# A change to a kernel

A Trainium2 kernel in Tile for eight cores. Each change is traced through the code before it is run; then its result is given, and at the end why.

## The inputs

From the reference program:

~~~python
kernel_name = 'mk_rec_standalone_d1_rec_r8_5ce131'
_drawn_inputs = setup_float32
def setup_float32(seed: int=0):
    np.random.seed(seed)
    _w = jnp.asarray
    def _rec_inputs():
        import jax
        import jax.numpy as jnp
        _rk = jax.random.key(0)
        r_inputs = -0.00171016 + 1.00035 * jax.random.normal(jax.random.fold_in(_rk, 1), (512, 40, 32), jnp.float32)
        return r_inputs
    r_inputs = _rec_inputs()
    def _L0_rec_setup():
        import jax, jax.numpy as jnp
        import numpy as np
        B, F0, K = (256, 40, 32)
        CIN_SIZE = [200, 200]
        def _cin(inputs, params):
            Bb, F0_, Kk = inputs.shape
            res = inputs
            outs = []
            for wq, wk, wv, cw in params:
                x0_wk = inputs * wk
                x0_wv = inputs * wv
                xi_wq = res * wq
                phi = jnp.einsum('bfk,bgk->bkfg', x0_wk, xi_wq)
                alpha = jax.nn.softmax(phi, axis=2)
                x = alpha * jnp.transpose(x0_wv, (0, 2, 1))[:, :, :, None]
                x = x.reshape(Bb, Kk, -1)
                out = jnp.einsum('bkc,cj->bjk', x, cw[0])
                outs.append(out)
                res = out
            cat = jnp.concatenate(outs, axis=1)
            return cat.sum(axis=-1)
        key = jax.random.key(0)
        ks = jax.random.split(key, 1 + 4 * len(CIN_SIZE))
        field_num = [F0] + CIN_SIZE
        d = {'inputs': jax.random.normal(ks[0], (B, F0, K), dtype=jnp.float32)}
        for i in range(len(CIN_SIZE)):
            d[f'wq{i}'] = jax.random.normal(ks[1 + 4 * i], (1, field_num[i], K), dtype=jnp.float32) * 0.05
            d[f'wk{i}'] = jax.random.normal(ks[2 + 4 * i], (1, F0, K), dtype=jnp.float32) * 0.05
            d[f'wv{i}'] = jax.random.normal(ks[3 + 4 * i], (1, F0, K), dtype=jnp.float32) * 0.05
            lim = (6.0 / (F0 * field_num[i] + field_num[i + 1])) ** 0.5
            d[f'cw{i}'] = jax.random.uniform(ks[4 + 4 * i], (1, F0 * field_num[i], field_num[i + 1]), minval=-lim, maxval=lim, dtype=jnp.float32)
        return d
    _L0_rec_all = _L0_rec_setup()
    _L0_rec_in = {k: v for k, v in _L0_rec_all.items() if k in ('wq0', 'wk0', 'wv0', 'cw0', 'wq1', 'wk1', 'wv1', 'cw1')}
    del _L0_rec_all
    return {'r_inputs': r_inputs, 'L0_rec_wq0': _L0_rec_in['wq0'], 'L0_rec_wk0': _L0_rec_in['wk0'], 'L0_rec_wv0': _L0_rec_in['wv0'], 'L0_rec_cw0': _L0_rec_in['cw0'], 'L0_rec_wq1': _L0_rec_in['wq1'], 'L0_rec_wk1': _L0_rec_in['wk1'], 'L0_rec_wv1': _L0_rec_in['wv1'], 'L0_rec_cw1': _L0_rec_in['cw1']}
def setup_float32(seed=0):
    import zlib
    import numpy as np
    out = dict(_drawn_inputs(seed))
    spreads = {}
    factors = {'L0_rec_wq0': 8.0, 'L0_rec_wk0': 8.0, 'L0_rec_wq1': 64.0, 'L0_rec_wk1': 64.0}
    for name, (base, spread) in spreads.items():
        noise = np.random.default_rng([zlib.crc32(name.encode()), seed]).standard_normal(out[name].shape)
        drawn = base * np.exp(spread * noise) if base else spread * noise
        out[name] = jnp.asarray(drawn.astype(out[name].dtype))
    for name, factor in factors.items():
        out[name] = (out[name] * factor).astype(out[name].dtype)
    return out
def setup_inputs():
    return {k: jnp.asarray(v).astype(jnp.bfloat16) for k, v in setup_float32(0).items()}
~~~

## The kernel

This version passes the check below. Parts that the changes do not touch are left out, as marked.

~~~python
import numpy as np
import concourse.bass as bass
import concourse.tile as tile
from concourse import mybir
BF = mybir.dt.bfloat16
F32 = mybir.dt.float32
AF = mybir.ActivationFunctionType
OP = mybir.AluOpType
AX = mybir.AxisListType
def input_shard_spec():
    return {"r_inputs": (("core_a", "core_b", "hbm"), None, None)}
def _consts():
    p = np.arange(128)
    kk = np.arange(16)
    c32 = np.arange(32)
    c16 = np.arange(16)
    cols = {}
    cols["I"] = np.eye(128)
    cols["mkk"] = np.repeat((p[:, None] % 16 == kk[None, :]), 10, axis=1)
    cols["mk16"] = (p[:, None] % 16 == kk[None, :])
    cols["m8"] = (np.arange(40)[None, :] % 8 == p[:, None] // 16)
    cols["SA"] = (p[:, None] % 32 == p[None, :] % 32)
    cols["SB"] = (p[:, None] % 8 == p[None, :] % 8)
    cols["SC"] = (p[:, None] % 8 == p[None, :] % 8) & (p[:, None] < 96)
    for u in range(2):
        cols[f"dK{u}"] = (c32[None, :] == u * 16 + p[:, None] % 16)
# ... lines 27 to 32 stand in the diff
        arrs.append(a.astype(np.float32))
        off += a.shape[1]
    tb = np.concatenate(arrs, axis=1)
    f = {}
    f["mfj"] = (p[:, None] // 32 == np.arange(4)[None, :])
    f["sgn"] = np.where((p[:, None] // 16) % 2 == 1, -1.0, 1.0)
    f["sC"] = (p[:, None] % 32 == c16[None, :])
    fn, fa, off = {}, [], 0
    for n, a in f.items():
        fn[n] = (off, a.shape[1])
        fa.append(a.astype(np.float32))
        off += a.shape[1]
    return names, tb, fn, np.concatenate(fa, axis=1)
def kernel(tc, ins, outs):
# ... lines 47 to 49 left out
    V, S, T, G = nc.vector, nc.scalar, nc.tensor, nc.gpsimd
    Q = nc.sync
    x = ins["r_inputs"]
    out = outs[0]
    cn, ctab, fn, ftab = _consts()
    ctab_d = nc.inline_tensor(ctab.astype(ml_dtypes.bfloat16), name="ctab")
    ftab_d = nc.inline_tensor(ftab, name="ftab")
    def v(t, off, *dims, p0=0, pn=None):
        base = t[:]
        ps, pc = base.ap[0]
        pn = pc - p0 if pn is None else pn
        return bass.AP(base.tensor, base.offset + p0 * ps + off, [[ps, pn]] + [list(q) for q in dims])
    def d(t, off, *dims):
        base = t[:]
        return bass.AP(base.tensor, base.offset + off, [list(q) for q in dims])
    with contextlib.ExitStack() as es:
        P = lambda name, bufs, **kw: es.enter_context(tc.tile_pool(name=name, bufs=bufs, **kw))
        cp = P("cp", 1)
        hp = P("hp", 2)
        qp = P("qp", 2)
        ep = P("ep", 1)
        dp = P("dp", 1, space=bass.MemoryType.DRAM)
        big = P("big", 3, space=bass.MemoryType.PSUM)
        pa = P("pa", 1, space=bass.MemoryType.PSUM)
        pb = P("pb", 1, space=bass.MemoryType.PSUM)
        def bankA():
# ... lines 76 to 81 stand in the diff
        S.preload_act_table_set("natural_log_exp_and_others")
        ct = cp.tile([128, ctab.shape[1]], BF, name="ct")
        ft = cp.tile([128, ftab.shape[1]], F32, name="ft")
# ... lines 85 to 90 stand in the diff
        def CB(n, *dims):
            a = C(n)
            return bass.AP(a.tensor, a.offset, [list(a.ap[0])] + [list(q) for q in dims])
        def F(n, j=0, w=1):
# ... lines 95 to 110 stand in the diff
        cw1b = cp.tile([80, 20, 200], BF, name="cw1b")
        vsel = [cp.tile([128, 8, 192], BF, name=f"vsel{i}") for i in range(2)]
        dB = cp.tile([128, 32 * 160], BF, name="dB")
        qn = cp.tile([128, 32, 40], BF, name="qn")
        qbb = cp.tile([128, 32, 4, 8], BF, name="qbb")
        mine = cp.tile([128, 400], BF, name="mine")
        C0 = (0, 3, 6, 7)
        cw0 = ins["L0_rec_cw0"]
        cw1 = ins["L0_rec_cw1"]
        G.memset(cw0b[96:128, :, :], 0.0)
# ... lines 121 to 126 left out
        Bd = dp.tile([8, 40, 200], BF, name="Bd")
        G.dma_start(out=d(Bd, 0, [200, 40], [8000, 8], [1, 200]), in_=d(cw0, 6400, [8000, 40], [200, 8], [1, 200]))
        for c in range(4):
            o, n = (0, 600) if c < 3 else (400, 200)
            G.dma_start(out=v(cw0b, o, [1, n], p0=32 * c, pn=32),
                        in_=d(Bd, C0[c] * 200 + o, [2000, 4], [8000, 8], [1, n]))
        Vd = dp.tile([4, 4, 40, 128], BF, name="Vd")
        Wd = dp.tile([4, 4, 4, 4, 384], BF, name="Wd")
        Qd = [dp.tile([8, 128, 200], BF, name=f"Qd{h}") for h in range(4)]
        Rd = [dp.tile([128, 200], BF, name=f"Rd{q}") for q in range(16)]
# ... lines 137 to 164 stand in the diff
            wqp = bankA()
            for gh in range(2):
                for kh in range(2):
                    T.matmul(wqp[:, kh * 200 + gh * 100:kh * 200 + gh * 100 + 100], lhsT=v(wqd, (gh * 2 + kh) * 128, [1, 128]),
                             rhs=C("I", 0, 100)[:, 0:100], start=True, stop=True)
            wq1r = cp.tile([128, 400], BF, name="wq1r")
            V.tensor_copy(wq1r[:], wqp[:, 0:400])
            wt["wq1r"] = wq1r
        st = {}
        def vload(h0, n):
            for h in range(h0, h0 + n):
                vn = hp.tile([80, 2, 16, 8], BF, name="vn")
                V.tensor_tensor(v(vn, 0, [128, 2], [1, 8], [8, 16]), v(xn, h * 256, [16, 2], [32, 8], [1, 16]),
                                v(wn, 64, [16, 2], [0, 8], [1, 16]), OP.mult)
                Q.dma_start(out=d(Vd, h * 20480, [128, 80], [10240, 2], [1, 128]), in_=vn[:])
            for c in range(4):
                Q.dma_start(out=d(Wd, c * 24576 + h0 * 1536, [384, n * 4], [6144, 4], [1, 384]),
                            in_=d(Vd, h0 * 20480 + C0[c] * 128, [5120, n * 4], [1280, 4], [1, 384]))
        def vread(h):
            vxa = hp.tile([128, 4, 10, 128], BF, name="vxa", bufs=1)
            for i in range(4):
                Q.dma_start(out=v(vxa, i * 1280, [1, 1280]), in_=d(Vd, h * 20480 + i * 5120, [1280, 4], [0, 32], [1, 1280]))
            vxb = hp.tile([128, 4, 384], BF, name="vxb", bufs=1)
# ... lines 188 to 196 stand in the diff
                    kh, b2 = divmod(i, 2)
                    T.matmul(xi[32 * i:32 * i + 32, g * 40:g * 40 + 40], lhsT=v(xd, (g * 2 + kh) * 128, [1, 32]),
                             rhs=C("I", 0, 80)[:, b2 * 40:b2 * 40 + 40], start=True, stop=True, skip_group_check=True)
            xr = hp.tile([128, 32, 40], BF, name="xr", bufs=4)
            q0 = hp.tile([128, 32, 40], BF, name="q0", bufs=1)
            a0s = hp.tile([128, 8, 40], BF, name="a0s", bufs=1)
            a1d = hp.tile([128, 8, 40, 2], BF, name="a1d", bufs=4)
            def amake(l):
                tmp = hp.tile([128, 8, 40], F32, name="atmp", bufs=1)
                V.tensor_tensor(tmp[:], v(xi, 0, [40, 8], [1, 40]), v(wks, l * 40, [0, 8], [1, 40]), OP.mult)
# ... lines 207 to 215 left out
            for u in range(2):
                L = big.tile([128, 2, 512], F32, name="big")
                for w in range(16):
                    g, i = divmod(u * 16 + w, 4)
                    kh, b2 = divmod(i, 2)
# ... lines 221 to 227 left out
            for i in range(4):
                for fj in range(4):
                    T.matmul(ab[32 * fj:32 * fj + 32, i * 80:i * 80 + 80], lhsT=C("I")[:, 32 * i:32 * i + 32],
                             rhs=v(a0s, fj * 10, [40, 8], [1, 10]), start=True, stop=True, skip_group_check=True)
            aB = hp.tile([128, 8, 4, 10], BF, name="aB", bufs=1)
            V.tensor_copy(v(aB, 0, [10, 4], [40, 8], [1, 10]), v(ab, 0, [80, 4], [10, 8], [1, 10]))
            st["xr", h], st["a1d", h] = xr, a1d
            st["e0", h] = (ep.tile([128, 4, 10, 128], BF, name="e0a", bufs=2), ep.tile([128, 4, 3, 128], BF, name="e0b", bufs=2))
            for hh in range(2):
                V.tensor_tensor(v(dB, hh * 2560, [160, 16], [10, 16], [1, 10]), v(aB, hh * 160, [10, 16], [0, 16], [1, 10]),
                                CB("mkk", [0, 16], [10, 16], [1, 10]), OP.mult)
                V.tensor_scalar(v(qn, hh * 640, [1, 640]), v(q0, hh * 640, [1, 640]), 0.0, None, OP.max)
# ... lines 240 to 248 stand in the diff
            if u < 4:
                i = u
                for j in range(2):
                    for w in range(2):
                        blk = (hh * 4 + j * 2 + w) * 4 + i
                        for fj in range(4):
                            T.matmul(v(L, j * 512 + w, [32, 10], [2, 16], p0=32 * fj, pn=32),
                                     lhsT=v(qn, blk * 40, [1, 32], p0=32 * fj, pn=32),
                                     rhs=v(dB, blk * 160, [1, 10], [10, 16], p0=32 * fj, pn=32),
                                     start=True, stop=True, skip_group_check=True)
                S.activation(v(e0a, i * 1280 + hh * 4, [2, 2], [8, 160], [1, 2]), v(L, 0, [512, 2], [2, 160], [1, 2]), AF.Exp)
            else:
                for i in range(4):
                    for g in range(4):
                        blk = (hh * 4 + g) * 4 + i
                        for c in range(4):
                            T.matmul(v(L, i * 256 + g, [64, 3], [4, 16], p0=32 * c, pn=32), lhsT=v(qbb, blk * 32, [1, 32]),
                                     rhs=v(dB, blk * 160 + C0[c], [1, 3], [10, 16]), start=True, stop=True, skip_group_check=True)
                S.activation(v(e0b, hh * 4, [384, 4], [8, 48], [1, 4]), v(L, 0, [256, 4], [4, 48], [1, 4]), AF.Exp)
# ... lines 268 to 331 stand in the diff
                T.matmul(pp[32 * h:32 * h + 16, 0:200], lhsT=C(f"sb{i % 2}"), rhs=o0[:, i, :], start=(i == 0), stop=(i == 3))
            V.tensor_copy(mine[32 * h:32 * h + 16, 0:200], pp[32 * h:32 * h + 16, 0:200])
        def l1pre(q):
            h, ql = divmod(q, 4)
            a1d, xr = st["a1d", h], st["xr", h]
            d1 = qp.tile([128, 2, 40, 16], BF, name="d1")
            V.tensor_tensor(v(d1, 0, [16, 80], [2, 8], [1, 2]), v(a1d, ql * 160, [2, 80], [0, 8], [1, 2]),
# ... lines 339 to 362 stand in the diff
            for f5 in range(5):
                for b2 in range(2):
                    for t in range(4):
                        T.matmul(sp[32 * t:32 * t + 32, 0:200], lhsT=C(f"dK{b2}"),
                                 rhs=v(e1, (t * 2 + b2) * 1000 + f5 * 200, [1, 200]),
                                 start=(f5 == 0 and b2 == 0), stop=(f5 == 4 and b2 == 1), skip_group_check=True)
            st["sp", q] = sp
        def l1r(q):
            sp = st["sp", q]
            S.activation(sp[:, 0:200], sp[:, 0:200], AF.Ln)
            r1 = qp.tile([128, 200], BF, name="r1")
            S.activation(r1[:], sp[:, 0:200], AF.Exp, scale=-1.0)
            Q.dma_start(out=d(Rd[q], 0, [200, 8], [1600, 16], [1, 200]), in_=r1[:])
            rr = qp.tile([128, 8, 200], BF, name="rr")
            Q.dma_start(out=v(rr, 0, [1, 1600]), in_=d(Rd[q], 0, [0, 8], [1600, 16], [1, 1600]))
            st["rr", q] = rr
        def l1norm(q):
            h, ql = divmod(q, 4)
            e1, rr, vs = st["e1", q], st["rr", q], vsel[q % 2]
            V.tensor_tensor(v(vs, 0, [192, 8], [40, 5], [1, 8]), v(st["xr", h], ql * 320, [40, 8], [8, 5], [1, 8]),
                            v(wt["wv1m"], 0, [40, 8], [8, 5], [1, 8]), OP.mult)
            for t in range(4):
                V.tensor_tensor(v(e1, t * 2000, [1000, 2], [200, 5], [1, 200]), v(e1, t * 2000, [1000, 2], [200, 5], [1, 200]),
                                v(rr, t * 400, [200, 2], [0, 5], [1, 200]), OP.mult)
        def l1k(q):
            h, ql = divmod(q, 4)
            e1, vs = st["e1", q], vsel[q % 2]
            kp = pa.tile([128, 512], F32, name="pa")
            for f5 in range(4):
                for kh in range(2):
                    for b in range(4):
                        blk = b // 2 * 4 + kh * 2 + b % 2
                        T.matmul(kp[32 * b:32 * b + 32, 0:200], lhsT=v(vs, blk * 192 + f5 * 32, [1, 32]),
                                 rhs=v(e1, blk * 1000 + f5 * 200, [1, 200]),
                                 start=(f5 == 0 and kh == 0), stop=(f5 == 3 and kh == 1), skip_group_check=True)
            for kh in range(2):
                for b in range(4):
                    blk = b // 2 * 4 + kh * 2 + b % 2
                    T.matmul(kp[32 * b:32 * b + 32, 200:400], lhsT=v(vs, blk * 192 + 160, [1, 32]),
                             rhs=v(e1, blk * 1000 + 800, [1, 200]),
                             start=(kh == 0), stop=(kh == 1), skip_group_check=True)
            xs = qp.tile([128, 2, 200], BF, name="xs")
# ... lines 405 to 416 stand in the diff
            seq = [[("a", c) for c in range(50) if c % 4 == i] + [("b", c) for c in range(20) if c % 4 == i] for i in range(4)]
            for n in range(max(len(s) for s in seq)):
                for i in range(4):
                    if n >= len(seq[i]):
                        continue
                    ty, c = seq[i][n]
                    if ty == "a":
                        lhsT, rhs = v(xa, c, [50, 16]), cw1a[:, c, :]
                    else:
# ... lines 426 to 526 stand in the diff
~~~

## The check

Each version is built for the chip and then run in the instruction-level simulator with its race detector on. The run must end, and the outputs must be finite and agree with the reference within bounds. A version can fail by a data race, a semaphore race, a deadlock, NaN or inf, wrong values, a read of memory that it has not written, or a refusal by the build. The simulator fills memory that was never written with NaN and refuses most reads of bytes that still belong to an earlier tile. Tile gives a tile its slot at its first write; tiles of one tag take their slots in the order in which the code first writes them, while other ready work may be reordered; a deadlock over slots is found when the kernel is built.

## Change 1, to the kernel above

~~~diff
--- before.py
+++ after.py
@@ -27,6 +27,10 @@
     for b2 in range(2):
         cols[f"sb{b2}"] = (c16[None, :] == (p[:, None] % 8) * 2 + b2)
     cols["Z"] = np.zeros((128, 32))
+    for g in range(8):
+        cols[f"Q{g}"] = (p[:, None] == c32[None, :] % 16 * 8 + g) * np.where(c32 >= 16, -1.0, 1.0)[None, :]
+    for b in range(4):
+        cols[f"R{b}"] = (p[:, None] % 64 // 16 == b) & (p[:, None] % 16 == p[None, :] % 16)
     names, arrs, off = {}, [], 0
     for n, a in cols.items():
         names[n] = (off, a.shape[1])
@@ -76,6 +80,8 @@
             return pa.tile([128, 512], F32, name="pa")
         def bankB():
             return pb.tile([128, 512], F32, name="pb")
+        def bankL2():
+            return big.tile([128, 2, 512], F32, name="big")
         def bankL():
             t = big.tile([128, 2, 512], F32, name="big")
             return t[:, 0, :]
@@ -85,6 +91,7 @@
         xn = cp.tile([80, 32, 32], BF, name="xn")
         wn = cp.tile([80, 5, 32], BF, name="wn")
         wqn = cp.tile([100, 2, 32], BF, name="wqn")
+        NC1 = cn["SA"][0]
         def C(n, p0=0, pn=128):
             o, w = cn[n]
             return ct[p0:p0 + pn, o:o + w]
@@ -95,16 +102,15 @@
             o, _ = fn[n]
             return ft[:, o + j:o + j + w]
         Q.dma_start(out=xn[:, 0:8, :], in_=d(x, 0, [32, 80], [2560, 8], [1, 32]))
-        S.dma_start(out=ct[:], in_=ctab_d[:])
-        Q.dma_start(out=wn[0:40, 0, :], in_=ins["L0_rec_wk0"][0, :, :])
-        S.dma_start(out=wn[0:40, 1, :], in_=ins["L0_rec_wq0"][0, :, :])
-        Q.dma_start(out=ft[:], in_=ftab_d[:])
-        S.dma_start(out=wn[0:40, 3, :], in_=ins["L0_rec_wk1"][0, :, :])
-        Q.dma_start(out=wn[0:40, 2, :], in_=ins["L0_rec_wv0"][0, :, :])
-        S.dma_start(out=wn[0:40, 4, :], in_=ins["L0_rec_wv1"][0, :, :])
+        S.dma_start(out=wn[0:40, 0, :], in_=ins["L0_rec_wk0"][0, :, :])
+        Q.dma_start(out=ct[:, 0:NC1], in_=ctab_d[:, 0:NC1])
+        S.dma_start(out=ft[:], in_=ftab_d[:])
+        Q.dma_start(out=wn[0:40, 1, :], in_=ins["L0_rec_wq0"][0, :, :])
+        S.dma_start(out=wn[0:40, 2, :], in_=ins["L0_rec_wv0"][0, :, :])
         Q.dma_start(out=wn[40:80, 2, :], in_=ins["L0_rec_wv0"][0, :, :])
         S.dma_start(out=wqn[:], in_=d(ins["L0_rec_wq1"], 0, [32, 100], [3200, 2], [1, 32]))
-        Q.dma_start(out=xn[:, 8:32, :], in_=d(x, 16 * 1280, [32, 80], [2560, 24], [1, 32]))
+        S.dma_start(out=wn[0:40, 3, :], in_=ins["L0_rec_wk1"][0, :, :])
+        S.dma_start(out=wn[0:40, 4, :], in_=ins["L0_rec_wv1"][0, :, :])
         cw0a = cp.tile([128, 10, 200], BF, name="cw0a")
         cw0b = cp.tile([128, 3, 200], BF, name="cw0b")
         cw1a = cp.tile([128, 50, 200], BF, name="cw1a")
@@ -137,28 +143,40 @@
         Xd = [dp.tile([16, 64, 200], BF, name=f"Xd{h}") for h in range(4)]
         wt = {}
         def weights0():
-            wd = hp.tile([40, 4, 2, 8, 16], BF, name="wd", tag="xd", bufs=1)
+            wd = hp.tile([40, 2, 2, 8, 16], BF, name="wd", bufs=1)
             V.tensor_copy(v(wd, 0, [128, 4], [16, 8], [1, 16]), v(wn, 0, [16, 4], [0, 8], [1, 16], pn=40))
-            V.tensor_copy(v(wd, 512, [128, 4], [16, 8], [1, 16]), v(wn, 96, [16, 4], [0, 8], [1, 16], pn=40))
             wis = bankA()
-            for wi, w in enumerate((0, 2)):
-                for i in range(4):
-                    kh, b2 = divmod(i, 2)
-                    T.matmul(wis[32 * i:32 * i + 32, wi * 40:wi * 40 + 40], lhsT=v(wd, (w * 2 + kh) * 128, [1, 32]),
-                             rhs=C("I", 0, 40)[:, 0:40], start=True, stop=True, skip_group_check=True)
+            for i in range(4):
+                kh, b2 = divmod(i, 2)
+                T.matmul(wis[32 * i:32 * i + 32, 0:40], lhsT=v(wd, kh * 128, [1, 32]),
+                         rhs=C("I", 0, 40)[:, 0:40], start=True, stop=True, skip_group_check=True)
             wks = cp.tile([128, 2, 40], F32, name="wks")
-            V.tensor_scalar(wks[:], v(wis, 0, [40, 2], [1, 40]), F("sgn"), None, OP.mult)
+            V.tensor_scalar(wks[:, 0, :], wis[:, 0:40], F("sgn"), None, OP.mult)
             wps = bankB()
-            for w in (1, 3):
-                for kh in range(2):
-                    T.matmul(wps[:, (w * 2 + kh) * 40:(w * 2 + kh) * 40 + 40], lhsT=v(wd, (w * 2 + kh) * 128, [1, 128]),
-                             rhs=C("I", 0, 40)[:, 0:40], start=True, stop=True)
+            for kh in range(2):
+                T.matmul(wps[:, kh * 40:kh * 40 + 40], lhsT=v(wd, (2 + kh) * 128, [1, 128]),
+                         rhs=C("I", 0, 40)[:, 0:40], start=True, stop=True)
             wq0s = cp.tile([128, 2, 2, 40], BF, name="wq0s")
-            V.tensor_scalar(wq0s[:], v(wps, 80, [40, 2], [0, 2], [1, 40]), F("sgn"), None, OP.mult)
+            V.tensor_scalar(wq0s[:], v(wps, 0, [40, 2], [0, 2], [1, 40]), F("sgn"), None, OP.mult)
+            wt.update(wks=wks, wq0s=wq0s)
+        def weights2():
+            wks = wt["wks"]
+            wd = hp.tile([40, 2, 2, 8, 16], BF, name="wd", bufs=1)
+            V.tensor_copy(v(wd, 0, [128, 4], [16, 8], [1, 16]), v(wn, 96, [16, 4], [0, 8], [1, 16], pn=40))
+            wis = bankB()
+            for i in range(4):
+                kh, b2 = divmod(i, 2)
+                T.matmul(wis[32 * i:32 * i + 32, 0:40], lhsT=v(wd, kh * 128, [1, 32]),
+                         rhs=C("I", 0, 40)[:, 0:40], start=True, stop=True, skip_group_check=True)
+            V.tensor_scalar(wks[:, 1, :], wis[:, 0:40], F("sgn"), None, OP.mult)
+            wps = bankB()
+            for kh in range(2):
+                T.matmul(wps[:, kh * 40:kh * 40 + 40], lhsT=v(wd, (2 + kh) * 128, [1, 128]),
+                         rhs=C("I", 0, 40)[:, 0:40], start=True, stop=True)
             wv1m = cp.tile([128, 2, 2, 2, 40], BF, name="wv1m")
             for g in range(2):
-                V.tensor_tensor(wv1m[:, g], v(wps, 240, [40, 2], [0, 2], [1, 40]), CB("m8", [0, 2], [0, 2], [1, 40]), OP.mult)
-            wt.update(wks=wks, wq0s=wq0s, wv1m=wv1m)
+                V.tensor_tensor(wv1m[:, g], v(wps, 0, [40, 2], [0, 2], [1, 40]), CB("m8", [0, 2], [0, 2], [1, 40]), OP.mult)
+            wt.update(wv1m=wv1m)
         def weights1():
             wqd = hp.tile([100, 2, 2, 16, 8], BF, name="wqd", tag="xd", bufs=1)
             V.tensor_copy(v(wqd, 0, [128, 4], [8, 16], [1, 8]), v(wqn, 0, [16, 4], [1, 16], [0, 8]))
@@ -188,9 +206,11 @@
             Q.dma_start(out=v(vxb, 0, [1, 1536]), in_=d(Wd, h * 1536, [6144, 16], [0, 8], [1, 1536]))
             st["vx", h] = vxa, vxb
         def prep(h, first=False, steady=False):
-            wks, wq0s = wt["wks"], wt["wq0s"]
             xd = hp.tile([80, 8, 2, 8, 16], BF, name="xd", tag="xd", bufs=1)
             V.tensor_copy(v(xd, 0, [128, 16], [16, 8], [1, 16]), v(xn, h * 256, [16, 16], [0, 8], [1, 16]))
+            if first:
+                yield
+            wks, wq0s = wt["wks"], wt["wq0s"]
             xi = bankB() if steady else bankA()
             for g in range(8):
                 for i in range(4):
@@ -240,9 +260,9 @@
                 for fj in range(4):
                     V.tensor_scalar(v(qbb, hh * 512 + fj * 8, [32, 16], [1, 8]), v(q0, hh * 640 + 32, [40, 16], [1, 8]),
                                     F("mfj", fj), 0.0, OP.mult, OP.max)
+            yield
             if first:
                 amake(1)
-            yield
         def l0unit(h, hh, u):
             e0a, e0b = st["e0", h]
             L = big.tile([128, 2, 512], F32, name="big")
@@ -268,64 +288,102 @@
         def l0rest(h, first=False):
             e0a, e0b = st["e0", h]
             vxa, vxb = st["vx", h]
-            wq1r = wt["wq1r"]
-            bk = bankL if first else bankB
             r0 = hp.tile([128, 2, 512], BF, name="r0", bufs=1)
-            for ty in range(2):
-                sp = bk() if ty else bankB()
-                nf = 10 if ty == 0 else 3
-                for f in range(nf):
-                    m = C("SA") if ty == 0 else C("SC" if f < 2 else "SB")
-                    src = v(e0a, f * 128, [1280, 4], [1, 128]) if ty == 0 else v(e0b, f * 128, [384, 4], [1, 128])
-                    T.matmul(v(sp, 0, [1, 512]), lhsT=m, rhs=src, start=(f == 0), stop=(f == nf - 1), skip_group_check=True)
-                    if f in (2, 5) and ty == 0:
-                        yield
-                yield
-                S.activation(v(sp, 0, [1, 512]), v(sp, 0, [1, 512]), AF.Ln)
-                S.activation(r0[:, ty, :], v(sp, 0, [1, 512]), AF.Exp, scale=-1.0)
             def norm(i):
                 V.tensor_tensor(e0a[:, i], e0a[:, i], v(r0, i * 128, [0, 10], [1, 128]), OP.mult)
                 V.tensor_tensor(e0a[:, i], e0a[:, i], vxa[:, i], OP.mult)
+            def normb():
+                V.tensor_tensor(e0b[:], e0b[:], v(r0, 512, [128, 4], [0, 3], [1, 128]), OP.mult)
+                V.tensor_tensor(e0b[:], e0b[:], v(vxb, 0, [384, 4], [1, 384]), OP.mult)
+            def inv(sp, o, n):
+                S.activation(v(sp, 0, [1, n]), v(sp, 0, [1, n]), AF.Ln)
+                S.activation(v(r0, o, [1, n]), v(sp, 0, [1, n]), AF.Exp, scale=-1.0)
+            def sumb(sp):
+                for f in range(3):
+                    T.matmul(v(sp, 0, [1, 512]), lhsT=C("SC" if f < 2 else "SB"), rhs=v(e0b, f * 128, [384, 4], [1, 128]),
+                             start=(f == 0), stop=(f == 2), skip_group_check=True)
             o0 = hp.tile([128, 4, 200], BF, name="o0", bufs=1)
             qs = hp.tile([128, 4, 2, 200], BF, name="qs", bufs=1)
             Os = {}
-            def contract(i, n0, n1):
-                i2, w = divmod(i, 2)
-                if n0 == 0 and w == 0:
-                    Os[i2] = bk() if i2 else bankB()
-                O = Os[i2]
-                for n in range(n0, n1):
+            def contract(n0, n1):
+                for nn in range(n0, n1):
+                    i, n = divmod(nn, 13)
+                    i2, w = divmod(i, 2)
+                    if n == 0 and w == 0:
+                        Os[i2] = bankL() if i2 and first else bankB()
+                    O = Os[i2]
                     l, r = (e0a[:, i, n, :], cw0a[:, n, :]) if n < 10 else (e0b[:, i, n - 10, :], cw0b[:, n - 10, :])
                     T.matmul(v(O, w * 200, [1, 200]), lhsT=l, rhs=r, start=(n == 0), stop=(n == 12), skip_group_check=True)
-                if n1 == 13 and w == 1:
-                    V.tensor_copy(o0[:, 2 * i2:2 * i2 + 2, :], v(O, 0, [200, 2], [1, 200]))
-                    qq = hp.tile([128, 2, 200], BF, name="qq", bufs=1)
-                    V.tensor_tensor(qq[:], o0[:, 2 * i2:2 * i2 + 2, :], v(wq1r, i2 * 200, [0, 2], [1, 200]), OP.mult)
-                    V.tensor_scalar(v(qs, i2 * 800, [400, 2], [1, 200]), qq[:], 0.0, None, OP.max)
-                    V.tensor_scalar(v(qs, i2 * 800 + 200, [400, 2], [1, 200]), qq[:], -1.0, 0.0, OP.mult, OP.max)
-                    Q.dma_start(out=d(Qd[h], i2 * 102400, [200, 128], [25600, 4], [1, 200]), in_=v(qs, i2 * 800, [200, 4], [1, 200]))
-                    Q.dma_start(out=v(st["q1", h], 0, [1, 1600], p0=64 * i2, pn=64), in_=d(Qd[h], i2 * 102400, [1600, 64], [1, 1600]))
-            st["q1", h] = hp.tile([128, 8, 200], BF, name="q1")
-            norm(0)
-            V.tensor_tensor(e0b[:], e0b[:], v(r0, 512, [128, 4], [0, 3], [1, 128]), OP.mult)
-            yield
-            V.tensor_tensor(e0b[:], e0b[:], v(vxb, 0, [384, 4], [1, 384]), OP.mult)
-            norm(1)
-            yield
-            norm(2)
-            contract(0, 0, 7)
-            yield
-            contract(0, 7, 13)
-            yield
-            norm(3)
-            contract(1, 0, 7)
-            yield
-            contract(1, 7, 13)
-            yield
-            for i in (2, 3):
-                contract(i, 0, 7)
-                yield
-                contract(i, 7, 13)
+                    if n == 12 and w == 1:
+                        V.tensor_copy(o0[:, 2 * i2:2 * i2 + 2, :], v(O, 0, [200, 2], [1, 200]))
+                        qq = hp.tile([128, 2, 200], BF, name="qq", bufs=2)
+                        V.tensor_tensor(qq[:], o0[:, 2 * i2:2 * i2 + 2, :], v(wq1r, i2 * 200, [0, 2], [1, 200]), OP.mult)
+                        if first:
+                            Os["q", i2] = qq
+                            continue
+                        V.tensor_scalar(v(qs, i2 * 800, [400, 2], [1, 200]), qq[:], 0.0, None, OP.max)
+                        V.tensor_scalar(v(qs, i2 * 800 + 200, [400, 2], [1, 200]), qq[:], -1.0, 0.0, OP.mult, OP.max)
+                        Q.dma_start(out=d(Qd[h], i2 * 102400, [200, 128], [25600, 4], [1, 200]), in_=v(qs, i2 * 800, [200, 4], [1, 200]))
+                        Q.dma_start(out=v(q1, 0, [1, 1600], p0=64 * i2, pn=64), in_=d(Qd[h], i2 * 102400, [1600, 64], [1, 1600]))
+            st["q1", h] = q1 = hp.tile([128, 8, 200], BF, name="q1")
+            if first:
+                us = [(h, hh, u) for u in range(5) for hh in range(2)]
+                for u in us[:4]:
+                    l0unit(*u)
+                for i in range(4):
+                    sp = (bankA, bankB)[i % 2]()
+                    for f in range(10):
+                        T.matmul(sp[:, 0:128], lhsT=C("SA"), rhs=e0a[:, i, f, :], start=(f == 0), stop=(f == 9))
+                    inv(sp, i * 128, 128)
+                    norm(i)
+                    if i < 3:
+                        for u in us[4 + 2 * i:6 + 2 * i]:
+                            l0unit(*u)
+                sp = bankA()
+                sumb(sp)
+                inv(sp, 512, 512)
+                normb()
+                weights1()
+                wq1r = wt["wq1r"]
+                contract(0, 52)
+                for gp in range(2):
+                    L = bankL2()
+                    for g4 in range(4):
+                        for i in range(4):
+                            T.matmul(L[32 * i:32 * i + 32, g4 // 2, g4 % 2 * 200:g4 % 2 * 200 + 200], lhsT=C(f"Q{gp * 4 + g4}"),
+                                     rhs=Os["q", i // 2][:, i % 2, :], start=True, stop=True, skip_group_check=True)
+                    S.activation(v(q1, gp * 800, [400, 2], [1, 400]), v(L, 0, [512, 2], [1, 400]), AF.Relu)
+                yield
+            else:
+                wq1r = wt["wq1r"]
+                sp = bankB()
+                for f in range(10):
+                    T.matmul(sp[:], lhsT=C("SA"), rhs=v(e0a, f * 128, [1280, 4], [1, 128]), start=(f == 0), stop=(f == 9))
+                    if f in (2, 5):
+                        yield
+                yield
+                inv(sp, 0, 512)
+                norm(0)
+                sp = bankB()
+                sumb(sp)
+                yield
+                inv(sp, 512, 512)
+                norm(1)
+                normb()
+                yield "idle"
+                norm(2)
+                contract(0, 9)
+                yield
+                contract(9, 18)
+                yield
+                norm(3)
+                contract(18, 26)
+                yield
+                contract(26, 35)
+                yield
+                contract(35, 44)
+                yield
+                contract(44, 52)
                 yield
             pp = bankB()
             for i in range(4):
@@ -339,24 +397,75 @@
                             CB("mk16", [0, 80], [2, 8], [1, 2]), OP.mult)
             st["d1", q] = d1
             st["e1", q] = ep.tile([128, 2, 4, 5, 200], BF, name="e1", bufs=3)
-        def l1pair(q, n):
+        def l1pair(q, n, gs=None):
             h, ql = divmod(q, 4)
             q1, d1, e1 = st["q1", h], st["d1", q], st["e1", q]
             def lmm(o, g, i, f5):
                 T.matmul(o, lhsT=v(d1, g * 640 + f5 * 128, [1, 128], p0=32 * i, pn=32),
                          rhs=v(q1, (ql * 2 + g) * 200, [1, 200], p0=32 * i, pn=32), start=True, stop=True, skip_group_check=True)
-            Ls = [big.tile([128, 2, 512], F32, name="big") for _ in range(2)]
-            for f in range(2):
+            Ls = [bankL2() for _ in range(2)]
+            for f in range(2 if gs is None else 1):
                 for i in range(4):
-                    g, f5 = (n // 2, n % 2 * 2 + f) if n < 4 else (f, 4)
+                    g, f5 = (n // 2, n % 2 * 2 + f) if n < 4 else (f if gs is None else gs, 4)
                     lmm(Ls[i // 2][:, i % 2, f * 200:f * 200 + 200], g, i, f5)
             for j in range(2):
                 if n < 4:
                     S.activation(v(e1, n // 2 * 4000 + j * 2000 + n % 2 * 400, [1000, 2], [1, 400]),
                                  v(Ls[j], 0, [512, 2], [1, 400]), AF.Exp)
-                else:
+                elif gs is None:
                     S.activation(v(e1, j * 2000 + 800, [1000, 2], [4000, 2], [1, 200]),
                                  v(Ls[j], 0, [512, 2], [200, 2], [1, 200]), AF.Exp)
+                else:
+                    S.activation(v(e1, gs * 4000 + j * 2000 + 800, [1000, 2], [1, 200]),
+                                 v(Ls[j], 0, [512, 2], [1, 200]), AF.Exp)
+        def tailS(g):
+            e1 = st["e1", 15]
+            sp = (bankA, bankB)[g]()
+            for f5 in range(5):
+                for b2 in range(2):
+                    for t in (2 * g, 2 * g + 1):
+                        T.matmul(sp[32 * t:32 * t + 32, 0:200], lhsT=C(f"dK{b2}"),
+                                 rhs=v(e1, (t * 2 + b2) * 1000 + f5 * 200, [1, 200]),
+                                 start=(f5 == 0 and b2 == 0), stop=(f5 == 4 and b2 == 1), skip_group_check=True)
+            st["tsp", g] = sp
+        def tailR(g):
+            sp = st["tsp", g]
+            S.activation(sp[64 * g:64 * g + 64, 0:200], sp[64 * g:64 * g + 64, 0:200], AF.Ln)
+            if g == 0:
+                st["tr1"] = qp.tile([128, 200], BF, name="r1")
+                st["trr"] = qp.tile([128, 8, 200], BF, name="rr")
+            r1, rr = st["tr1"], st["trr"]
+            S.activation(r1[64 * g:64 * g + 64, :], sp[64 * g:64 * g + 64, 0:200], AF.Exp, scale=-1.0)
+            L = bankL2()
+            for b in range(4):
+                T.matmul(L[:, b // 2, b % 2 * 200:b % 2 * 200 + 200], lhsT=C(f"R{b}", 64 * g, 64), rhs=r1[64 * g:64 * g + 64, :],
+                         start=True, stop=True, skip_group_check=True)
+            S.copy(v(rr, g * 800, [400, 2], [1, 400]), v(L, 0, [512, 2], [1, 400]))
+        def tailN(g):
+            e1, rr = st["e1", 15], st["trr"]
+            for t in (2 * g, 2 * g + 1):
+                V.tensor_tensor(v(e1, t * 2000, [1000, 2], [200, 5], [1, 200]), v(e1, t * 2000, [1000, 2], [200, 5], [1, 200]),
+                                v(rr, t * 400, [200, 2], [0, 5], [1, 200]), OP.mult)
+        def tailK(g):
+            e1, vs = st["e1", 15], vsel[1]
+            xa, xb = st["xa"]
+            kp = (bankA, bankB)[g]()
+            for part in range(2):
+                fr = range(4) if part == 0 else (4,)
+                for kh in range(2):
+                    for f5 in fr:
+                        for b in (2 * g, 2 * g + 1):
+                            blk = b // 2 * 4 + kh * 2 + b % 2
+                            T.matmul(kp[32 * b:32 * b + 32, part * 200:part * 200 + 200],
+                                     lhsT=v(vs, blk * 192 + (160 if part else f5 * 32), [1, 32]),
+                                     rhs=v(e1, blk * 1000 + f5 * 200, [1, 200]),
+                                     start=(f5 == fr[0] and kh == 0), stop=(f5 == fr[-1] and kh == 1), skip_group_check=True)
+            xs = qp.tile([128, 2, 200], BF, name="xs")
+            V.tensor_copy(xs[64 * g:64 * g + 64], kp[64 * g:64 * g + 64, 0:400].rearrange("p (a b) -> p a b", a=2))
+            for b in (2 * g, 2 * g + 1):
+                eng = (Q, S)[b % 2]
+                eng.dma_start(out=v(xa, (12 + b) * 50, [1, 50]), in_=v(xs, 0, [50, 4], [1, 50], p0=32 * b, pn=32))
+                eng.dma_start(out=v(xb, (12 + b) * 20, [1, 20]), in_=v(xs, 200, [20, 10], [1, 20], p0=32 * b, pn=8))
         def l1S(q):
             e1 = st["e1", q]
             sp = pa.tile([128, 512], F32, name="pa")
@@ -405,12 +514,19 @@
             V.tensor_copy(xs[:], kp[:, 0:400].rearrange("p (a b) -> p a b", a=2))
             for a in range(2):
                 Q.dma_start(out=d(Xd[h], ql * 4 * 12800 + a * 6400, [12800, 4], [1, 6400]), in_=xs[:, a, :])
-        def fin(h):
+        def finload(h, nb):
             xa = hp.tile([128, 16, 50], BF, name="xa", bufs=1)
             xb = hp.tile([80, 16, 20], BF, name="xb", bufs=1)
-            Q.dma_start(out=v(xa, 0, [50, 16], [1, 50]), in_=d(Xd[h], 0, [50, 128], [12800, 16], [1, 50]))
-            Q.dma_start(out=v(xb, 0, [20, 16], [1, 20]), in_=d(Xd[h], 6400, [20, 80], [12800, 16], [1, 20]))
-            yield
+            Q.dma_start(out=v(xa, 0, [50, nb], [1, 50]), in_=d(Xd[h], 0, [50, 128], [12800, nb], [1, 50]))
+            Q.dma_start(out=v(xb, 0, [20, nb], [1, 20]), in_=d(Xd[h], 6400, [20, 80], [12800, nb], [1, 20]))
+            st["xa"] = xa, xb
+        def fin(h):
+            if h < 3:
+                finload(h, 16)
+                yield "idle"
+                yield "idle"
+                yield "idle"
+            xa, xb = st["xa"]
             fp = bankB()
             for i in range(4):
                 T.matmul(fp[32 * i:32 * i + 32, 0:200], lhsT=C("Z"), rhs=cw1a[:, 0, :], start=True, stop=False, skip_group_check=True)
@@ -426,101 +542,141 @@
                         lhsT, rhs = v(xb, c, [20, 16]), cw1b[:, c, :]
                     T.matmul(fp[32 * i:32 * i + 16, 0:200], lhsT=lhsT, rhs=rhs, start=False, stop=(n == len(seq[i]) - 1),
                              skip_group_check=True)
-                if n % 6 == 5:
+                if n in (8,):
                     yield
             yield
             fs = hp.tile([128, 200], F32, name="fs", bufs=1)
             V.tensor_copy(fs[:], fp[:, 0:200])
             f2 = bankB()
-            T.matmul(f2[32 * h:32 * h + 16, 0:200], lhsT=F("sC", 0, 16), rhs=fs[:], start=True, stop=True)
-            V.tensor_copy(mine[32 * h:32 * h + 16, 200:400], f2[32 * h:32 * h + 16, 0:200])
+            o = 32 * h if h < 3 else 0
+            T.matmul(f2[o:o + 16, 0:200], lhsT=F("sC", 0, 16), rhs=fs[:], start=True, stop=True)
+            if h < 3:
+                V.tensor_copy(mine[o:o + 16, 200:400], f2[o:o + 16, 0:200])
+            else:
+                V.tensor_copy(mine2[:], f2[0:16, 0:200])
         B = []
+        LU = {(0, 2): 1, (4, 4): 2, (8, 2): 3}
+        def warm(n=3):
+            t = bankB()
+            for _ in range(n):
+                T.matmul(t[:, 0:400], lhsT=C("I"), rhs=cw1a[:, 0:2, :], start=True, stop=True)
         def bstep():
             while B:
                 try:
-                    next(B[0])
+                    if next(B[0]) == "idle":
+                        warm()
                     return
                 except StopIteration:
                     B.pop(0)
+            warm()
         def run(g):
             for _ in g:
                 pass
         def units(h):
             return [(h, hh, u) for hh in range(2) for u in range(5)]
+        g0 = prep(0, True)
+        next(g0)
         weights0()
         vload(0, 1)
         vread(0)
-        run(prep(0, True))
-        for u in units(0):
-            l0unit(*u)
-        weights1()
+        Q.dma_start(out=ct[:, NC1:], in_=ctab_d[:, NC1:])
+        Q.dma_start(out=xn[:, 8:32, :], in_=d(x, 16 * 1280, [32, 80], [2560, 24], [1, 32]))
+        next(g0)
+        next(g0)
+        weights2()
+        run(g0)
         run(l0rest(0, True))
+        l1pre(0)
         run(prep(1))
-        for u in units(1):
-            l0unit(*u)
         vload(1, 3)
-        vread(1)
-        r1g = l0rest(1)
-        for _ in range(6):
-            next(r1g)
-        def late(h):
-            vread(h)
+        def after(h, g, load=False):
+            if load:
+                vread(h)
             while ("u", h) not in st:
-                yield
-            yield from l0rest(h)
-        def after(h, g):
-            while ("u", h) not in st:
-                yield
+                yield "idle"
             yield from g
         def loadw():
             for n in range(5):
                 G.dma_start(out=v(cw1a, n * 2000, [1, 2000]), in_=d(cw1, n * 2000, [10000, 128], [1, 2000]))
                 yield
             G.dma_start(out=v(cw1b, 0, [1, 4000]), in_=d(cw1, 32 * 40000, [4000, 80], [1, 4000]))
-        B.extend([prep(2, steady=True), r1g, after(2, prep(3, steady=True)), late(2), late(3), fin(0), fin(1)])
         lw = loadw()
+        next(lw)
+        def rest(h):
+            yield from l0rest(h)
+        mine2 = cp.tile([16, 200], BF, name="mine2")
+        for h in range(1, 4):
+            B.append(after(h, rest(h), True))
+            if h < 3:
+                B.append(prep(h + 1, steady=True))
+        B.extend([fin(0), fin(1)])
+        us = []
         with tc.manual_schedule(engines={mybir.EngineType.PE, mybir.EngineType.Activation}):
-            us = []
             for q in range(16):
-                l1pre(q)
-                if 3 <= q < 9:
+                if q:
+                    l1pre(q)
+                if 1 <= q < 7:
                     next(lw, None)
                 for s in range(5):
-                    l1pair(q, s)
+                    if q < 15:
+                        l1pair(q, s)
+                    elif s == 2:
+                        l1pair(q, 4, 0)
+                    else:
+                        l1pair(q, (0, 1, 0, 2, 3)[s])
                     if s == 0 and q > 0:
                         l1S(q - 1)
                         if q > 1:
                             l1norm(q - 2)
                     elif s == 3 and q > 1:
                         l1k(q - 2)
-                    else:
+                    elif q < 15:
                         bstep()
+                        if q in (1, 2, 3, 5, 6, 7, 9, 10, 11):
+                            bstep()
                     if s == 1 and q > 0:
                         l1r(q - 1)
+                    if q == 15 and s == 3:
+                        tailS(0)
                     if us:
                         for _ in range(2):
-                            st["u", us[0][0]] = len(us) == 1 or st.pop(("u", us[0][0]), 0)
-                            if len(us) > 1:
-                                st.pop(("u", us[0][0]))
+                            hu = us[0][0]
                             l0unit(*us.pop(0))
+                            if not us:
+                                st["u", hu] = True
                         bstep()
-                    if (q, s) in ((1, 0), (3, 4)):
-                        us = units(2 + q // 2)
-            l1S(15)
+                    if (q, s) in LU:
+                        us = units(LU[q, s])
+                    if (q, s) == (13, 4):
+                        B.append(fin(2))
             l1norm(14)
-            l1r(15)
+            l1pair(15, 4, 1)
+            tailR(0)
             l1k(14)
-            l1norm(15)
             while B:
                 bstep()
-            run(fin(2))
-            l1k(15)
+            finload(3, 12)
+            tailS(1)
+            V.tensor_tensor(v(vsel[1], 0, [192, 8], [40, 5], [1, 8]), v(st["xr", 3], 3 * 320, [40, 8], [8, 5], [1, 8]),
+                            v(wt["wv1m"], 0, [40, 8], [8, 5], [1, 8]), OP.mult)
+            tailN(0)
+            tailR(1)
+            tailN(1)
+            tailK(0)
+            tailK(1)
             run(fin(3))
+        every2 = hp.tile([16, 8, 200], BF, name="every2", tag="qs", bufs=1)
         every = hp.tile([128, 8, 400], BF, name="every", tag="vxa", bufs=1)
         with tc.collective(replica_groups=[list(range(8))], shared_outs=[every[:]], sems=1) as cc:
             (recv,) = cc.sems
             cc.remote_dma_broadcast_einops(every[:], mine[:], remote_sem=recv, repeat="R p f -> S p R f")
             cc.wait_inc(recv, 16, acquire=[every[:]])
+        with tc.collective(replica_groups=[list(range(8))], shared_outs=[every2[:]], sems=1) as cc:
+            (recv,) = cc.sems
+            cc.remote_dma_broadcast_einops(every2[:], mine2[:], remote_sem=recv, repeat="R p f -> S p R f")
+            cc.wait_inc(recv, 16, acquire=[every2[:]])
         for h in range(4):
-            nc.sync.dma_start(out=d(out, h * 16 * 400, [400, 16], [64 * 400, 8], [1, 400]),
-                              in_=v(every, 0, [400, 8], [1, 400], p0=32 * h, pn=16))
+            n = 400 if h < 3 else 200
+            Q.dma_start(out=d(out, h * 16 * 400, [400, 16], [64 * 400, 8], [1, n]),
+                        in_=v(every, 0, [400, 8], [1, n], p0=32 * h, pn=16))
+        Q.dma_start(out=d(out, 48 * 400 + 200, [400, 16], [64 * 400, 8], [1, 200]), in_=every2[:])
~~~

### Trace

1. Hunks in order.
- Constants: Q0..Q7 [128,32] and R0..R3 [128,128] are appended to `ct`.
- `bankL2` is a helper on tag big; `NC1` splits the `ct` load. Input DMAs are reordered, and `ct[:, NC1:]` and `xn[:, 8:32]` load later.
- `weights0` is split into `weights0` and `weights2`, with its own tag wd. `prep` gets an early yield, and `amake(1)` moves behind a yield.
- `l0rest`: the first call takes a new path (per-i sums, Q matmuls instead of the Qd trip); the steady path is regrouped.
- `l1pair` gains `gs`; tailS/R/N/K serve q=15 through tags pa, pb, big, r1, rr, xs, xa, xb.
- `fin` is split with `finload`; h=3 goes to `mine2`. `warm` writes tag pb.
- The driver has a new LU table and B list; a second collective uses `every2` on tag qs.

2. Constants and early loads. The columns before SA are I, mkk, mk16, m8. Before `ct[:, NC1:]` is issued, only `C("I")` is visibly read, in `weights0`. `prep(0)` and `vload(0, 1)` read xn 0:8. All five wn rows, ft and wqn still have a writer. Closed.

3. Weights. The wd copy gives four 128-element groups: wk0 kh0/kh1, wq0 kh0/kh1. `wps` is written at kh*40 and read at offset 0, where the old code used 80. `weights2` reads wn at 96 (rows 3, 4), and its `wps` read at 0 replaces 240. For the first prep, `xi` is in bankA and stays live until `amake(1)`; `weights2` takes only bankB, so no slot is wanted twice. Hidden yields in `prep` decide where the third `next(g0)` stops; those lines are left out, but `amake(1)` follows the last printed yield.

4. First `l0rest`. `us` runs (u0,hh0),(u0,hh1),(u1,..): four before the loop, then u2 after i=0, u3 after i=1, u4 after i=2. The sum for i needs u=i: i=2 uses units issued at i=0, i=3 those issued at i=1, and `sumb` follows u4. Banks alternate A, B, A, B, then A, then wqp in A after `inv` has read the sum.

5. Does the Q matmul reproduce the DRAM trip? The old path put p of tile i, sign s, at partition 64*i2 + 32w + 16s + p//8, slot p%8. The new column c selects p = (c%16)*8+g with sign -1 for c>=16, at partition 32i+c, slot gp*4+g4. These are the same places. Relu gives both halves. `qq` has bufs=2, so both halves stay live. Each bank holds 2×200 columns of separate start/stop matmuls, with no accumulation. Equal.

6. Space. New bytes per partition: ct 1536, wd 1024, qq 800, mine2 400; every2 (3200) fits qs (3200). Printed tiles: cp 63300, hp 57504, ep 74624 (e1 3×16000, e0a 20480, e0b 6144), qp 13920. The total is 209348 against about 208 KiB, and rounding adds about a hundred bytes. It fits on the printed tiles, by about 3.5 KiB.

7. Does `warm` take pb while a generator holds it? "idle" is yielded in `after` (nothing held), in `l0rest` after `inv(sp, 512, 512)` has read the second sum, and in `fin` before `fp`. The trailing `warm()` runs with B empty. `Os[0]` lives only across plain yields. Its cw1a operand, rows 0:2, comes from the `next(lw)` before the loop. Closed.

8. Driver counts. Units of h=1 run (0,3) to (1,2). `rest(1)` needs 12 nexts: one at (1,2), two each at (1,3), (1,4), (2,1), (2,2), (2,4), so the 11th is at (2,4) and q1 is ready before q=4. The 12th is at (3,1) and starts prep(2), which has about nine nexts before the units at (5,0). u,2 is set at (5,4). `rest(2)`'s 11th is at (7,2), its 12th at (7,4), where prep(3) gets its first next and then a second; (8,1) and (8,2) give two more before its units start at (8,3). That is four nexts; prep needs its hidden yields plus one, so up to three hidden yields fit. Those lines are left out. dB, qn and qbb are rewritten only after the previous h's units, since prep follows `rest` in B.

9. `rest(3)` starts at (9,2) and has its 11th at (11,1), before q=12. fin(0) begins at (11,2), after l1k(3) at (5,3). fin(1) begins at (12,2), after l1k(7) at (9,3). fin(2) is appended after (13,4) and l1k(11) is at (13,3). xa/xb with one slot pass in that order.

10. Tail order. For q=15, pairs run 0, 1, (4,g0), 2, 3, then (4,g1). `tailS(0)` reads blocks 0..3, complete at s=2. It takes bankA after `l1k(13)`; `tailR(0)` reads it before `l1k(14)` wants pa. `tailS(1)` takes bankB after B is drained, `tailR(1)` reads it, and then `tailK(1)` and `fp` take it. No cycle over slots.

11. tailR values. The old rr[p, j] = r1[16j + p%16]. The R matmul contracts 64g+16b+p%16 into slot 4g+b, the same. lhsT and rhs both start at partition 64g. rr and r1 reuse q=13's slots, last read by `l1norm(13)` at (15,0).

12. tailK. vsel[1] is rewritten after l1k(13). Part 0 closes before part 1 starts in each quadrant; the Trainium skill's PSUM page says `first_mm` clears bits and not data, so columns 0:200 survive. xa wants element 50P+c of a 32×200 block: `[50, 4],[1, 50]` over 32 partitions gives P=4r+m. xb: 8 rows × 10 × 20 gives P=10r+m. Each side's partitions stay in dim 0, as the skill's DMA page requires. `finload(3, 12)` covers blocks 0..11 from l1k(12..14), all issued earlier; 12+b completes 16.

13. Is `mine[96:112, 200:400]` read unwritten? The broadcast sends all of `mine`, and that corner now has no printed writer. Rows 16:32 had none in the passing code either; an initialising line could sit in the omitted 121 to 126. The output takes n=200 for h=3, so the corner never reaches `out`; `every2` supplies columns 200:400 at 48*400+200.

14. The second collective has its own `every2`, receive semaphore and `acquire`. All cores issue both in the same order. The qs slot's last reader is the Qd store of h=3. Whether the builder separates the two semaphores is not printed; nothing shown makes them share one.

15. Weighing. No printed line breaks a value, a slot order or a first write. The riskiest new access is `fin(3)` reading xa, filled from `finload(3, 12)` and four direct copies; `(12 + b) * 50` closes it. Remaining doubts are prep's hidden yields, the narrow space and the paired collectives. The forecast is a pass.

Verdict before the run: it passes the check (chance of passing: 77 in 100).

### Result

The version passed the check.

## Why change 1 passed

A near version deadlocked:

~~~text
concourse.bass_interp.DeadlockException: Deadlock detected!
Tile xd_809 (needed by I-810, InstTensorCopy from kernel.py::210) is waiting for a slot of tag 'xd' (without tag= or offset=, a tile's tag is its name) of pool 'hp' (bufs=1); all of that tag's slots are held by wqd_676.
Tile pa_404 (needed by I-405, InstMatmult from kernel.py::336) is waiting for a slot of tag 'pa' (without tag= or offset=, a tile's tag is its name) of pool 'pa' (bufs=1); all of that tag's slots are held by pa_215.
[cut]
~~~

From that version to this one:

~~~diff
--- before.py
+++ after.py
@@ -164,5 +164,5 @@
             wd = hp.tile([40, 2, 2, 8, 16], BF, name="wd", bufs=1)
             V.tensor_copy(v(wd, 0, [128, 4], [16, 8], [1, 16]), v(wn, 96, [16, 4], [0, 8], [1, 16], pn=40))
-            wis = bankA()
+            wis = bankB()
             for i in range(4):
                 kh, b2 = divmod(i, 2)
@@ -556,5 +556,5 @@
                 V.tensor_copy(mine2[:], f2[0:16, 0:200])
         B = []
-        LU = {(0, 2): 1, (4, 4): 2, (8, 4): 3}
+        LU = {(0, 2): 1, (4, 4): 2, (8, 2): 3}
         def warm(n=3):
             t = bankB()
@@ -584,9 +584,7 @@
         next(g0)
         next(g0)
-        r0g = l0rest(0, True)
-        next(r0g)
         weights2()
         run(g0)
-        run(r0g)
+        run(l0rest(0, True))
         l1pre(0)
         run(prep(1))
@@ -635,5 +633,5 @@
                     elif q < 15:
                         bstep()
-                        if q in (1, 2, 3, 5, 6, 7):
+                        if q in (1, 2, 3, 5, 6, 7, 9, 10, 11):
                             bstep()
                     if s == 1 and q > 0:
~~~

The new build could most easily break on the single slot of tag pa. `prep(0)` puts `xi` in it through `bankA()`, and `xi` stays held until `amake(1)`, past the last printed `yield`. `run(g0)` stands before `run(l0rest(0, True))`, so that read precedes the sums' first `bankA()`. `weights2` uses `bankB()`.

The near version did `next(r0g)` first. The only yield in that branch is at its end, so every sum, `weights1()` and the contraction came before `weights2()` and `run(g0)`. By line number, kernel.py::336 is the sum matmul into `sp[:, 0:128]` (I-405), which waits for pa_215. That is `xi`: no later tile can take the slot while `xi` holds it. `amake(1)` frees `xi` but multiplies by the second row of `wks`, which `weights2` writes. Its `wis` was in pa as well, queued behind that sum. xd_809, `prep(1)`'s tile, waits for wqd_676 because `weights1`'s matmuls write `wqp`, which queues in pa behind the sums.

Of the four hunks, the reorder and `bankB()` touch this cycle, and both look necessary (neither alone was run); the other two change the later driver. With only the reorder, `wis` in pa waits for `xi`, whose last reader needs `wis`. With only `bankB()`, `wis` queues behind `Os[0]`, which needs the blocked sums.

The rule is the stated slot order, with which the message agrees: a tag's tiles are first written in code order, and a slot frees after its tile's last reader when, as for `xi`, that read is the tile's last access.

On a chip. No chip run of this version is shown, and a pass in the simulator leaves that open.

The trace in hindsight. The forecast was right. Step 3 decided it: `xi` "stays live until `amake(1)`; weights2 takes only bankB". Step 4 lists the sums' banks but does not note that `weights2()` must come first, and step 15 ranks `fin(3)` as riskiest instead.

Two steps are false. Step 6: "hp 57504" adds up to 57824 on the printed tiles, so the total is 209668, not "209348", leaving about 3,200 bytes, not "about 3.5 KiB". It still fits. Step 11 says that rr and r1 were "last read by `l1norm(13)`"; that holds for rr only, since r1 was last read by the store to `Rd` in `l1r(13)`, which is earlier still.

Steps 3 and 8 rest on prep's left-out yields, step 13 on lines 121 to 126, step 14 on an unseen builder rule. The pass settles these for the check: the schedule builds, the unwritten-looking corner of `mine` raises nothing, and the two collectives run.

To carry over. When a staged generator keeps a tile in a one-slot tag until after its last yield, check that every later first write to that tag comes after the resume, or that nothing the resumed step waits for needs the same tag or stands behind such a write.
